# First phase (L0): weight staging spread over idle activation buffers with one load semaphore per weight, relaxed weight waits on the tensor engine, and a reordered vector-engine step in the loop

A Trainium2 kernel in raw Bass, reviewed for correctness before it was run.

## The reference

~~~python
import numpy as np
import jax
import jax.numpy as jnp
def _softmax(x, axis=-1):
    return jax.nn.softmax(x, axis=axis)
def _gelu(x):
    return jax.nn.gelu(x, approximate=True)
def _silu(x):
    return jax.nn.silu(x)
def _sigmoid(x):
    return jax.nn.sigmoid(x)
def _layernorm(x, axis=-1, eps=1e-05):
    m = jnp.mean(x, axis=axis, keepdims=True)
    v = jnp.var(x, axis=axis, keepdims=True)
    return (x - m) / jnp.sqrt(v + eps)
def _scatter_add(tgt, idx, src, axis=0):
    return tgt.at[idx].add(src)
def _segment_sum(src, seg, n):
    return jax.ops.segment_sum(src, seg, n)
kernel_name = 'mk_adj_preln_d2_adj_r2_aa0d4d'
def setup_inputs(seed: int=0):
    np.random.seed(seed)
    _w = jnp.asarray
    def _rec_inputs():
        import jax
        import jax.numpy as jnp
        _gk = jax.random.key(seed)
        x = -0.0004039 + 1 * jax.random.normal(jax.random.fold_in(_gk, 1), (128, 128, 384), jnp.float32)
        _w = (1.0 + jnp.arange(128, dtype=jnp.float32)) ** (-0.5)
        _w = _w / _w.mean()
        _pij = jnp.clip(0.0625 * _w[:, None] * _w[None, :], 0.0, 1.0)
        _a = jax.random.uniform(jax.random.fold_in(_gk, 2), (128, 128, 128)) < _pij
        _af = _a.astype(jnp.float32)
        adj = _af
        return (x, adj)
    x, adj = _rec_inputs()
    def _L0_gnn_setup():
        import jax, jax.numpy as jnp
        import numpy as np
        B, S, H, L = (32, 256, 384, 2)
        def _layer_norm(z, a, b, eps=0.001):
            mu = jnp.mean(z, axis=-1, keepdims=True)
            sigma = jnp.std(z, axis=-1, keepdims=True, ddof=1)
            return (z - mu) / (sigma + eps) * a + b
        key = jax.random.key(seed)
        ks = jax.random.split(key, 6)
        hidden_state = jax.random.normal(ks[0], (B, S, H), dtype=jnp.float32)
        adjacency_matrix = (jax.random.uniform(ks[1], (B, S, S)) < 0.2).astype(jnp.float32)
        W_left = 0.05 * jax.random.normal(ks[2], (L, H, H), dtype=jnp.float32)
        W_right = 0.05 * jax.random.normal(ks[3], (L, H, H), dtype=jnp.float32)
        W_lin = 0.05 * jax.random.normal(ks[4], (L, H, H), dtype=jnp.float32)
        b_lin = jnp.zeros((L, H), dtype=jnp.float32)
        ln_a = jnp.ones((L, H), dtype=jnp.float32)
        ln_b = jnp.zeros((L, H), dtype=jnp.float32)
        return {'hidden_state': hidden_state, 'adjacency_matrix': adjacency_matrix, 'W_left': W_left, 'W_right': W_right, 'W_lin': W_lin, 'b_lin': b_lin, 'ln_a': ln_a, 'ln_b': ln_b}
    _L0_gnn_all = _L0_gnn_setup()
    _L0_gnn_in = {k: v for k, v in _L0_gnn_all.items() if k in ('W_left', 'W_right', 'W_lin', 'b_lin', 'ln_a', 'ln_b')}
    del _L0_gnn_all
    def _L1_gnn_setup():
        import jax, jax.numpy as jnp
        import numpy as np
        B, L, H = (8, 1024, 384)
        LN_EPS = 1e-12
        key = jax.random.key(seed)
        ks = jax.random.split(key, 10)
        hidden_state = jax.random.normal(ks[0], (B, L, H), dtype=jnp.float32)
        adjacency = jax.random.randint(ks[1], (B, L, L), 0, 2).astype(jnp.float32)
        bound = 1.0 / np.sqrt(H)
        W_left = jax.random.normal(ks[2], (H, H), dtype=jnp.float32) * np.sqrt(2.0 / (H + H))
        b_left = jax.random.uniform(ks[3], (H,), minval=-bound, maxval=bound, dtype=jnp.float32)
        W_self = jax.random.normal(ks[4], (H, H), dtype=jnp.float32) * np.sqrt(2.0 / (H + H))
        b_self = jax.random.uniform(ks[5], (H,), minval=-bound, maxval=bound, dtype=jnp.float32)
        W_right = jax.random.normal(ks[6], (H, H), dtype=jnp.float32) * np.sqrt(2.0 / (H + H))
        b_right = jax.random.uniform(ks[7], (H,), minval=-bound, maxval=bound, dtype=jnp.float32)
        gamma = jnp.ones((H,), dtype=jnp.float32)
        beta = jnp.zeros((H,), dtype=jnp.float32)
        return {'hidden_state': hidden_state, 'adjacency': adjacency, 'W_left': W_left, 'b_left': b_left, 'W_self': W_self, 'b_self': b_self, 'W_right': W_right, 'b_right': b_right, 'gamma': gamma, 'beta': beta}
    _L1_gnn_all = _L1_gnn_setup()
    _L1_gnn_in = {k: v for k, v in _L1_gnn_all.items() if k in ('W_left', 'b_left', 'W_self', 'b_self', 'W_right', 'b_right', 'gamma', 'beta')}
    del _L1_gnn_all
    return {'x': x, 'adj': adj, 'L0_gnn_W_left': _L0_gnn_in['W_left'], 'L0_gnn_W_right': _L0_gnn_in['W_right'], 'L0_gnn_W_lin': _L0_gnn_in['W_lin'], 'L0_gnn_b_lin': _L0_gnn_in['b_lin'], 'L0_gnn_ln_a': _L0_gnn_in['ln_a'], 'L0_gnn_ln_b': _L0_gnn_in['ln_b'], 'L1_gnn_W_left': _L1_gnn_in['W_left'], 'L1_gnn_b_left': _L1_gnn_in['b_left'], 'L1_gnn_W_self': _L1_gnn_in['W_self'], 'L1_gnn_b_self': _L1_gnn_in['b_self'], 'L1_gnn_W_right': _L1_gnn_in['W_right'], 'L1_gnn_b_right': _L1_gnn_in['b_right'], 'L1_gnn_gamma': _L1_gnn_in['gamma'], 'L1_gnn_beta': _L1_gnn_in['beta']}
def reference(x, adj, L0_gnn_W_left, L0_gnn_W_right, L0_gnn_W_lin, L0_gnn_b_lin, L0_gnn_ln_a, L0_gnn_ln_b, L1_gnn_W_left, L1_gnn_b_left, L1_gnn_W_self, L1_gnn_b_self, L1_gnn_W_right, L1_gnn_b_right, L1_gnn_gamma, L1_gnn_beta):
    import jax
    import jax.numpy as jnp
    def _L0_gnn_ref(hidden_state, adjacency_matrix, W_left, W_right, W_lin, b_lin, ln_a, ln_b):
        import jax, jax.numpy as jnp
        import numpy as np
        B, S, H, L = (32, 256, 384, 2)
        def _layer_norm(z, a, b, eps=0.001):
            mu = jnp.mean(z, axis=-1, keepdims=True)
            sigma = jnp.std(z, axis=-1, keepdims=True, ddof=1)
            return (z - mu) / (sigma + eps) * a + b
        temper = float(np.sqrt(H))
        adj = adjacency_matrix
        adj_tri = jnp.triu(adj, k=1)
        diag_mask = jnp.triu(adj, k=0) - adj_tri
        h = hidden_state
        for l in range(L):
            m_left = jnp.einsum('bsh,oh->bso', h, W_left[l])
            m_right = jnp.einsum('bsh,oh->bso', h, W_right[l])
            u_left = jnp.einsum('bih,bjh->bij', h, m_left) / temper
            u_right = jnp.einsum('bih,bjh->bij', h, m_right) / temper
            u = u_left * adj_tri + u_left * diag_mask + u_right * jnp.swapaxes(adj_tri, 1, 2)
            delta_exp_u = jnp.exp(u) * adj
            attention = delta_exp_u / (jnp.sum(delta_exp_u, axis=2, keepdims=True) + 1e-10)
            h_lin = jnp.einsum('bsh,oh->bso', h, W_lin[l]) + b_lin[l]
            ctx = jnp.matmul(attention, h_lin)
            h = jax.nn.relu(_layer_norm(ctx, ln_a[l], ln_b[l]))
        return h
    def _L1_gnn_ref(hidden_state, adjacency, W_left, b_left, W_self, b_self, W_right, b_right, gamma, beta):
        import jax, jax.numpy as jnp
        import numpy as np
        B, L, H = (8, 1024, 384)
        LN_EPS = 1e-12
        h = hidden_state
        d = h.shape[-1]
        n = h.shape[1]
        u = jnp.einsum('bld,bmd->blm', h, h) / jnp.sqrt(jnp.asarray(d, h.dtype))
        p = jax.nn.softmax(u, axis=-1)
        delta = p * adjacency
        attn = delta / (jnp.sum(delta, axis=2, keepdims=True) + 1e-10)
        h_left = jnp.einsum('bld,ed->ble', h, W_left) + b_left
        h_self = jnp.einsum('bld,ed->ble', h, W_self) + b_self
        h_right = jnp.einsum('bld,ed->ble', h, W_right) + b_right
        i = jnp.arange(n)[:, None]
        j = jnp.arange(n)[None, :]
        attn_left = jnp.where(j > i, attn, 0.0)
        attn_right = jnp.where(j < i, attn, 0.0)
        diag_a = jnp.diagonal(attn, axis1=1, axis2=2)
        ctx = jnp.einsum('blm,bmd->bld', attn_left, h_left) + diag_a[..., None] * h_self + jnp.einsum('blm,bmd->bld', attn_right, h_right)
        mu = jnp.mean(ctx, axis=-1, keepdims=True)
        var = jnp.mean(jnp.square(ctx - mu), axis=-1, keepdims=True)
        o = (ctx - mu) / jnp.sqrt(var + LN_EPS) * gamma + beta
        return jax.nn.relu(o)
    h = jnp.maximum(_layernorm(x, axis=-1), 0.0)
    x = x + _L0_gnn_ref(h, adj, L0_gnn_W_left, L0_gnn_W_right, L0_gnn_W_lin, L0_gnn_b_lin, L0_gnn_ln_a, L0_gnn_ln_b)
    h = jnp.maximum(_layernorm(x, axis=-1), 0.0)
    x = x + _L1_gnn_ref(h, adj, L1_gnn_W_left, L1_gnn_b_left, L1_gnn_W_self, L1_gnn_b_self, L1_gnn_W_right, L1_gnn_b_right, L1_gnn_gamma, L1_gnn_beta)
    return x
_drawn_inputs = setup_inputs
def setup_inputs(seed=0):
    import zlib
    import numpy as np
    out = dict(_drawn_inputs(seed))
    spreads = {'L0_gnn_b_lin': (0.0, 0.1),
     'L0_gnn_ln_a': (1.0, 0.2),
     'L0_gnn_ln_b': (0.0, 0.1),
     'L1_gnn_gamma': (1.0, 0.2),
     'L1_gnn_beta': (0.0, 0.1)}
    factors = {'L0_gnn_W_right': 4.124,
     'L1_gnn_b_left': 4.995,
     'L1_gnn_b_self': 8.0,
     'L1_gnn_b_right': 3.07}
    for name, (base, spread) in spreads.items():
        noise = np.random.default_rng([zlib.crc32(name.encode()), seed]).standard_normal(out[name].shape)
        drawn = base * np.exp(spread * noise) if base else spread * noise
        out[name] = jnp.asarray(drawn.astype(out[name].dtype))
    for name, factor in factors.items():
        out[name] = (out[name] * factor).astype(out[name].dtype)
    return out
~~~

## The kernel before

This version passed the check below.

Parts that the change does not touch are left out, as marked.

~~~python
from contextlib import ExitStack
import concourse.bass as bass
from concourse import mybir
F32 = mybir.dt.float32
F32R = mybir.dt.float32r
ALU = mybir.AluOpType
ACT = mybir.ActivationFunctionType
AX_X = mybir.AxisListType.X
P = 128
G = 4
A, B = 0, 1
def psum_jobs(order, banks, rounds, extra=0):
    return {job: ((extra + m) % banks, rounds + (extra + m) // banks + 1) for m, job in enumerate(order)}
def l0_phase(nc, x, adj, adj_t, w_left, w_right, w_lin_t, b_lin, ln_cols, ln_a1, ln_b1, x2):
    n_graphs, S, H = x.shape
    groups = n_graphs // G
    KC = H // P
    GS = G * S
    HV = H + 2
    LN_EPS = 1e-5
    SIGMA_EPS = 1e-3
    SUM_EPS = 1e-10
    TEMPER = float(H) ** 0.5
    UNBIAS = H / (H - 1.0)
    NUMBERS = (-0.5, 0.5, -1.0, LN_EPS, UNBIAS, SIGMA_EPS)
    RSQRT, SQRT, RECIP, N_LN_EPS, N_UNBIAS, N_SIGMA_EPS = range(6)
    assert S == P and H % P == 0
    with ExitStack() as ctx:
        def sb(name, shape, dt=F32):
            return ctx.enter_context(nc.sbuf_tensor(name, shape, dt))
        def sem(name):
            return ctx.enter_context(nc.semaphore("l0_" + name))
        def sems(name, n=2):
            return [sem(f"{name}{i}") for i in range(n)]
        w_hi = [[sb(f"w_hi{s}{w}", [P, KC, H], F32R) for w in range(3)] for s in (A, B)]
        w_lo = [[sb(f"w_lo{s}{w}", [P, KC, H], F32R) for w in range(3)] for s in (A, B)]
        bias = sb("bias", [P, 2, H])
        cols = sb("cols", [P, 2, KC])
# ... lines 39 to 42 left out
        num = sb("num", [P, len(NUMBERS), G])
        xin = sb("xin", [P, G, H])
        xres = sb("xres", [P, G, H])
        adj_n = [sb(f"adj_n{s}", [P, G, S]) for s in (A, B)]
        adj_tr = [sb(f"adj_tr{s}", [P, G, S]) for s in (A, B)]
        m_left = [sb(f"m_left{s}", [P, G, S]) for s in (A, B)]
        m_right = [sb(f"m_right{s}", [P, G, S]) for s in (A, B)]
        ht = [sb(f"ht{s}", [P, KC, GS]) for s in (A, B)]
        ht_hi = [sb(f"ht_hi{s}", [P, KC, GS], F32R) for s in (A, B)]
        ht_lo = [sb(f"ht_lo{s}", [P, KC, GS], F32R) for s in (A, B)]
        pt_hi = sb("pt_hi", [P, KC, 2, GS], F32R)
        pt_lo = sb("pt_lo", [P, KC, 2, GS], F32R)
        val = sb("val", [P, G, H])
        val_hi = sb("val_hi", [P, G, HV], F32R)
        val_lo = sb("val_lo", [P, G, HV], F32R)
        um = sb("um", [P, 2, G, S])
        eu = sb("eu", [P, G, S])
        eu_hi = sb("eu_hi", [P, G, S], F32R)
        eu_lo = sb("eu_lo", [P, G, S], F32R)
        c = [sb(f"c{s}", [P, G, HV]) for s in (A, B)]
        rsum = [sb(f"rsum{s}", [P, 2, G]) for s in (A, B)]
        stats = [sb(f"stats{s}", [P, G, 6]) for s in (A, B, 2)]
        mv = [sb(f"mv{s}", [P, G, 2]) for s in (A, B, 2)]
        inv = [sb(f"inv{s}", [P, 4, G]) for s in (A, B, 2)]
        pp = [ctx.enter_context(nc.psum_tensor(f"pp{i}", [P, 512], F32)) for i in range(3)]
        pq = [ctx.enter_context(nc.psum_tensor(f"pq{i}", [P, 512], F32)) for i in range(5)]
        p_full, p_empty = sems("p_full", 3), sems("p_empty", 3)
        q_full, q_empty = sems("q_full", 5), sems("q_empty", 5)
        ident_zero, ident_ready = sem("ident_zero"), sem("ident_ready")
        consts_loaded = sem("consts_loaded")
        consts_set = sem("consts_set")
        w_loaded, w_hi_ready, w_ready = sems("w_loaded"), sem("w_hi_ready"), sem("w_ready")
        x_loaded, xres_loaded, x2_stored = sem("x_loaded"), sem("xres_loaded"), sem("x2_stored")
        adj_loaded = sems("adj_loaded")
        masks_ready = sems("masks_ready")
        z_ready = sems("z_ready")
        ht_lo_ready = sems("ht_lo_ready")
        pt_hi_ready = sems("pt_hi_ready")
        val_hi_ready, val_lo_ready = sems("val_hi_ready"), sems("val_lo_ready")
        scores_summed, exp_ready = sems("scores_summed"), sems("exp_ready")
        e_ready, e_hi_ready, e_lo_ready = sems("e_ready"), sems("e_hi_ready"), sems("e_lo_ready")
        rsum_eps, rsum_ready, c_scaled = sems("rsum_eps"), sems("rsum_ready"), sems("c_scaled")
        bn_ready, mv_ready = sems("bn_ready", 3), sems("mv_ready", 3)
        inv_step, inv_ready = sems("inv_step", 3), sems("inv_ready", 3)
        fin_z, fin_a, fin_b, x2_ready = sem("fin_z"), sem("fin_a"), sem("fin_b"), sem("x2_ready")
        x_g = x.rearrange("(g b) s h -> g s b h", b=G)
        x2_g = x2.rearrange("(g b) s h -> g s b h", b=G)
        adj_g = adj.rearrange("(g b) i j -> g i b j", b=G)
        adj_t_g = adj_t.rearrange("(g b) j i -> g j b i", b=G)
        def jobs(t, a, b, n, f):
            order_p, order_q = [], []
            if a:
                order_p += [("pt", A, j) for j in range(2 * KC)]
            if f:
                order_q += [("ctx", B, i) for i in range(G)]
            if b:
                order_p += [("ht", B, k) for k in range(KC)]
            if a:
                order_q += [("val", A, 0), ("val", A, 1), ("u", A, 0), ("u", A, 1), ("val", A, 2), ("val", A, 3)]
            if b:
                order_p += [("pt", B, j) for j in range(2 * KC)]
            if a:
                order_q += [("ctx", A, i) for i in range(G)]
            if b:
                order_q += [("u", B, 0), ("u", B, 1)] + [("val", B, i) for i in range(G)]
            if n:
                order_p += [("ht", A, k) for k in range(KC)]
            if isinstance(t, int):
                n_a, n_b = min(t, groups) if t > 0 else 0, max(0, min(t - 1, groups))
                n_n, n_f = min(t + 1, groups), max(0, t - 2)
                rounds_q, extra_q = divmod(10 * n_a + 6 * n_b + 4 * n_f, 5)
                return {**psum_jobs(order_p, 3, 2 * n_a + 3 * n_b + n_n),
                        **psum_jobs(order_q, 5, rounds_q, extra_q)}
            return {**psum_jobs(order_p, 3, 6 * t - 2), **psum_jobs(order_q, 5, 4 * t - 3, 1)}
        def bank_of(job, table):
            ring = (pp, p_full, p_empty) if job[0] in ("ht", "pt") else (pq, q_full, q_empty)
            n, use = table[job]
            return ring[0][n], ring[1][n], ring[2][n], use
        def run(engine, iteration):
            def flags(t):
                return 0 <= t < groups, 1 <= t <= groups, -1 <= t < groups - 1, 2 <= t <= groups + 1
            for t in range(-1, 3):
                iteration(t, *flags(t))
            with engine.Fori(3, groups - 1) as t:
                iteration(t, True, True, True, True)
            for t in range(groups - 1, groups + 2):
                iteration(t, *flags(t))
        block = ctx.enter_context(nc.Block())
        @block.sync
        def _(sp):
            def load_x(g):
                sp.dma_start(xin[:], x_g[g]).then_inc(x_loaded, 16)
            def load_adj(s, g):
                sp.dma_start(adj_tr[s][:], adj_t_g[g]).then_inc(adj_loaded[s], 16)
                sp.dma_start(adj_n[s][:], adj_g[g]).then_inc(adj_loaded[s], 16)
            load_x(0)
            sp.dma_start(cols[:], ln_cols).then_inc(consts_loaded, 16)
            sp.dma_start(bias[:], b_lin.partition_broadcast(P)).then_inc(consts_loaded, 16)
            sp.dma_start(a1[:], ln_a1.partition_broadcast(P)).then_inc(consts_loaded, 16)
            sp.dma_start(b1[:], ln_b1.partition_broadcast(P)).then_inc(consts_loaded, 16)
            for n, (s, w) in enumerate((s, w) for s in (A, B) for w in range(3)):
                staging = (val, xres)[n % 2]
                src = (w_left, w_right, w_lin_t)[w][s].rearrange("(k p) n -> p k n", p=P)
                if n >= 2:
                    sp.wait_ge(w_ready, n - 1)
                sp.dma_start(staging[:, 0:KC, :], src).then_inc(w_loaded[n % 2], 16)
            def iteration(t, a, b, n, f):
                at = isinstance(t, int)
                if n and not (at and t < 0):
                    sp.wait_ge(ht_lo_ready[A], KC * (t + 1))
                    load_x(t + 1)
                if a:
                    if not at or t >= 1:
                        sp.wait_ge(e_ready[A], t)
                    load_adj(A, t)
                if b:
                    if not at or t >= 2:
                        sp.wait_ge(e_ready[B], t - 1)
                    load_adj(B, t - 1)
                if f:
                    sp.wait_ge(x2_ready, t - 1)
                    sp.dma_start(x2_g[t - 2], xres[:]).then_inc(x2_stored, 16)
                    sp.wait_ge(x2_stored, 16 * (t - 1))
                if b:
                    if at and t == 1:
                        sp.wait_ge(w_ready, 6)
                    sp.dma_start(xres[:], x_g[t - 1]).then_inc(xres_loaded, 16)
            run(sp, iteration)
        @block.tensor
        def _(pe):
            def open_bank(job, table):
                bank, full, empty, use = bank_of(job, table)
                if not isinstance(use, int) or use > 1:
                    pe.wait_ge(empty, use - 1)
                return bank, full
            def transposes(s, table, src):
                for k in range(KC):
                    bank, full = open_bank(("ht", s, k), table)
                    for i in range(G):
                        mm = pe.transpose(bank[:, i * S:(i + 1) * S], src[:, i, k * P:(k + 1) * P], ident[:])
                    mm.then_inc(full, 1)
            def split_product(out, pairs):
                last = len(pairs) - 1
                for n, ((l_hi, l_lo), (r_hi, r_lo)) in enumerate(pairs):
                    pe.matmul(out, l_hi, r_hi, start=(n == 0), stop=False)
                    pe.matmul(out, l_hi, r_lo, start=False, stop=False)
                    mm = pe.matmul(out, l_lo, r_hi, start=False, stop=(n == last))
                return mm
            def project(s, table):
                for j in range(2 * KC):
# ... lines 193 to 195 left out
                    split_product(bank[:], [
                        ((w_hi[s][w][:, k, cut], w_lo[s][w][:, k, cut]), (ht_hi[s][:, k, :], ht_lo[s][:, k, :]))
                        for k in range(KC)]).then_inc(full, 1)
            def values(s, graphs, table):
                for i in graphs:
                    bank, full = open_bank(("val", s, i), table)
                    cut = slice(i * S, (i + 1) * S)
                    split_product(bank[:, 0:H], [
                        ((ht_hi[s][:, k, cut], ht_lo[s][:, k, cut]), (w_hi[s][2][:, k, :], w_lo[s][2][:, k, :]))
                        for k in range(KC)]).then_inc(full, 1)
            def scores(s, table):
                for half in range(2):
                    bank, full = open_bank(("u", s, half), table)
                    for i in (2 * half, 2 * half + 1):
                        cut = slice(i * S, (i + 1) * S)
                        at = (i % 2) * 2 * S
                        mm = split_product(bank[:, at:at + 2 * S].rearrange("p (w i) -> p w i", w=2), [
                            ((ht_hi[s][:, k, cut], ht_lo[s][:, k, cut]), (pt_hi[:, k, :, cut], pt_lo[:, k, :, cut]))
                            for k in range(KC)])
                    mm.then_inc(full, 1)
            def context(s, g, table):
                pe.wait_ge(e_lo_ready[s], g + 1)
                for i in range(G):
                    pe.wait_ge(val_lo_ready[s], G * g + i + 1)
                    bank, full = open_bank(("ctx", s, i), table)
                    split_product(bank[:, 0:HV], [
                        ((eu_hi[:, i, :], eu_lo[:, i, :]), (val_hi[:, i, :], val_lo[:, i, :]))]).then_inc(full, 1)
            pe.wait_ge(ident_ready, 1)
            def iteration(t, a, b, n, f):
                table = jobs(t, a, b, n, f)
                if isinstance(t, int) and t == 0:
                    pe.wait_ge(w_ready, 3)
                if isinstance(t, int) and t == 1:
                    pe.wait_ge(w_ready, 6)
                if a:
                    pe.wait_ge(ht_lo_ready[A], KC * (t + 1))
                    project(A, table)
                if f:
                    context(B, t - 2, table)
                if b:
                    pe.wait_ge(z_ready[B], t)
                    transposes(B, table, c[A])
                if a:
                    values(A, (0, 1), table)
                    _, _, empty, use = bank_of(("pt", A, 2 * KC - 1), table)
                    pe.wait_ge(empty, use)
                    scores(A, table)
                    values(A, (2, 3), table)
                if b:
                    pe.wait_ge(ht_lo_ready[B], KC * t)
                    project(B, table)
                if a:
                    context(A, t, table)
                if b:
                    _, _, empty, use = bank_of(("pt", B, 2 * KC - 1), table)
                    pe.wait_ge(empty, use)
                    scores(B, table)
                    values(B, (0,), table)
                if n:
                    pe.wait_ge(z_ready[A], t + 2)
                    transposes(A, table, xin)
                if b:
                    values(B, (1, 2, 3), table)
            run(pe, iteration)
        @block.scalar
        def _(act):
            def turned(s, table):
                for k in range(KC):
                    bank, full, empty, use = bank_of(("ht", s, k), table)
                    act.wait_ge(full, use)
                    affine = {} if s == A else {"scale": cols[:, 0, k:k + 1], "bias": cols[:, 1, k:k + 1]}
                    act.activation(ht_hi[s][:, k, :], bank[:], ACT.Relu, **affine)
                    act.activation(ht[s][:, k, :], bank[:], ACT.Relu, **affine).then_inc(empty, 1)
            def pt_high(s, js, table):
                for j in js:
# ... lines 271 to 273 left out
            def val_high(s, graphs, table):
                for i in graphs:
                    _, _, empty, use = bank_of(("val", s, i), table)
                    act.wait_ge(empty, use)
                    act.copy(val_hi[:, i, 0:H], val[:, i, :]).then_inc(val_hi_ready[s], 1)
            def exponential(s, g):
                act.wait_ge(scores_summed[s], g + 1)
# ... lines 281 to 297 left out
            def iteration(t, a, b, n, f):
# ... lines 299 to 301 left out
                if f:
                    if not isinstance(t, int) or t >= 3:
                        act.wait_ge(x2_ready, t - 2)
                    context_out(B, table)
# ... lines 306 to 332 left out
        def _(dve):
            def moments(s, g, src, step):
                for i in range(G):
                    if step is not None:
                        dve.wait_ge(step, G * g + i + 1)
                    bn = dve.bn_stats(stats[s][:, i, :], src[:, i, 0:H])
                bn.then_inc(bn_ready[s], 1)
                dve.wait_ge(consts_set, 1)
# ... lines 341 to 343 left out
                ag.then_inc(mv_ready[s], 1)
            def centre(s, g, src):
                dve.wait_ge(inv_ready[s], g + 1)
                for i in range(G):
                    z = dve.tensor_scalar(src[:, i, 0:H], src[:, i, 0:H], mv[s][:, i, 0:1],
                                          inv[s][:, 3, i:i + 1], ALU.subtract, ALU.mult)
                return z
            def turned_low(s, table):
                for k in range(KC):
                    _, _, empty, use = bank_of(("ht", s, k), table)
                    dve.wait_ge(empty, use)
                    dve.tensor_tensor(ht_lo[s][:, k, :], ht[s][:, k, :], ht_hi[s][:, k, :].bitcast(F32),
                                      ALU.subtract).then_inc(ht_lo_ready[s], 1)
            def pt_low(s, g, js, table):
                for j in js:
                    bank, _, empty, use = bank_of(("pt", s, j), table)
# ... lines 360 to 362 left out
            def values_out(s, graphs, table, free, free_count):
                for i in graphs:
                    bank, full, empty, use = bank_of(("val", s, i), table)
                    dve.wait_ge(full, use)
                    if free is not None:
                        dve.wait_ge(free, free_count + i)
                    dve.tensor_tensor(val[:, i, :], bank[:, 0:H], bias[:, s, :], ALU.add).then_inc(empty, 1)
            def masked(s, g, table):
                dve.wait_ge(masks_ready[s], g + 1)
# ... lines 372 to 374 left out
                    two = slice(2 * half, 2 * half + 2)
                    u = bank[:].rearrange("p (b w i) -> p b w i", b=2, w=2)
                    dve.tensor_tensor(um[:, 0, two, :], u[:, :, 0, :], m_left[s][:, two, :], ALU.mult)
                    dve.tensor_tensor(um[:, 1, two, :], u[:, :, 1, :], m_right[s][:, two, :], ALU.mult).then_inc(empty, 1)
            def e_low(s, g):
                dve.wait_ge(e_hi_ready[s], g + 1)
                dve.tensor_tensor(eu_lo[:], eu[:], eu_hi[:].bitcast(F32), ALU.subtract).then_inc(e_lo_ready[s], 1)
            def inverse_sums(s, g, table):
                _, _, empty, use = bank_of(("ctx", s, G - 1), table)
                dve.wait_ge(empty, use)
                dve.tensor_scalar(rsum[s][:, 0, :], c[s][:, :, H], SUM_EPS, None, ALU.add).then_inc(rsum_eps[s], 1)
                dve.wait_ge(rsum_eps[s], g + 1)
                dve.reciprocal(rsum[s][:, 1, :], rsum[s][:, 0, :]).then_inc(rsum_ready[s], 1)
            for n, number in enumerate(NUMBERS):
                dve.memset(num[:, n, :], number)
            dve.memset(val_hi[:, :, H:H + 1].bitcast(F32), 1.0)
            dve.memset(val_hi[:, :, H + 1:HV].bitcast(F32), 0.0)
            dve.memset(val_lo[:, :, H:HV].bitcast(F32), 0.0).then_inc(consts_set, 1)
            def front(g):
                dve.wait_ge(x_loaded, 16 * (g + 1))
                moments(2, g, xin, None)
            def split_weights(s):
                for w in range(3):
                    n = 3 * s + w
                    staging = (val, xres)[n % 2]
                    dve.wait_ge(w_loaded[n % 2], 16 * (n // 2 + 1))
                    dve.tensor_copy(w_hi[s][w][:], staging[:, 0:KC, :]).then_inc(w_hi_ready, 1)
                    dve.wait_ge(w_hi_ready, n + 1)
                    dve.tensor_tensor(w_lo[s][w][:], staging[:, 0:KC, :], w_hi[s][w][:].bitcast(F32),
                                      ALU.subtract).then_inc(w_ready, 1)
            def iteration(t, a, b, n, f):
                table = jobs(t, a, b, n, f)
                at = isinstance(t, int)
                if at and t == 0:
                    split_weights(A)
                    split_weights(B)
                    dve.wait_ge(consts_loaded, 4 * 16)
                if a:
                    pt_low(A, t, range(0, 2), table)
                if b:
                    centre(A, t - 1, c[A]).then_inc(z_ready[B], 1)
                if a:
                    pt_low(A, t, range(2, 2 * KC), table)
                if f:
                    inverse_sums(B, t - 2, table)
                if b:
                    turned_low(B, table)
                if f:
                    moments(B, t - 2, c[B], c_scaled[B])
                free = (val_lo_ready[B], G * (t - 2) + 1) if not at or t >= 2 else (None, 0)
                if a:
                    values_out(A, (0, 1), table, *free)
                    masked(A, t, table)
                    values_out(A, (2, 3), table, *free)
                if f:
                    centre(B, t - 2, c[B]).then_inc(fin_z, 1)
                if n:
                    front(t + 1)
                if b:
                    pt_low(B, t - 1, range(0, 2), table)
                if a:
                    e_low(A, t)
                if b:
                    pt_low(B, t - 1, range(2, 4), table)
                if n:
                    centre(2, t + 1, xin).then_inc(z_ready[A], 1)
                if b:
                    pt_low(B, t - 1, range(4, 2 * KC), table)
                if a:
                    inverse_sums(A, t, table)
                    moments(A, t, c[A], c_scaled[A])
                free = (val_lo_ready[A], G * t + 1) if not at or t < groups else (val_lo_ready[A], G * (groups - 1) + 1)
                if b:
                    masked(B, t - 1, table)
                    values_out(B, (0,), table, *free)
                if n:
                    turned_low(A, table)
                if b:
                    values_out(B, (1, 2, 3), table, *free)
                    e_low(B, t - 1)
                if f:
                    dve.wait_ge(fin_b, t - 1)
                    dve.wait_ge(xres_loaded, 16 * (t - 1))
                    dve.scalar_tensor_tensor(xres[:], c[B][:, :, 0:H], 0.0, xres[:], ALU.max,
                                             ALU.add).then_inc(x2_ready, 1)
            run(dve, iteration)
        @block.gpsimd
        def _(pool):
            pool.memset(ident[:], 0.0).then_inc(ident_zero, 1)
            pool.wait_ge(ident_zero, 1)
            pool.affine_select(out=ident[:], in_=ident[:], compare_op=ALU.not_equal, fill=1.0, base=0,
                               pattern=[[-1, P]], channel_multiplier=1).then_inc(ident_ready, 1)
# ... lines 467 to 491 left out
            def values_low(s, g, graphs):
                for i in graphs:
                    pool.wait_ge(val_hi_ready[s], G * g + i + 1)
                    pool.tensor_tensor(val_lo[:, i, 0:H], val[:, i, :], val_hi[:, i, 0:H].bitcast(F32),
                                       ALU.subtract).then_inc(val_lo_ready[s], 1)
            def sum_scores(s, g, table):
# ... lines 498 to 537 left out
def l1_phase(nc, x2, adj_t, w_left_t, w_self_t, w_right_t, biases, gamma, beta, out):
    n_graphs, S, H = x2.shape
    groups = n_graphs // G
    KC = H // P
    GS = G * S
    HV = H + 2
    FRONT_EPS = 1e-5
    LN_EPS = 1e-12
    SUM_EPS = 1e-10
    SCALE = 1.0 / float(H) ** 0.5
    NUMBERS = (-0.5, -1.0, FRONT_EPS, LN_EPS)
    RSQRT, NEGATE, N_FRONT_EPS, N_LN_EPS = range(4)
    FRONT, END = 0, 1
    LEFT, RIGHT, SELF = 0, 1, 2
    with ExitStack() as ctx:
        def sb(name, shape, dt=F32):
            return ctx.enter_context(nc.sbuf_tensor("l1_" + name, shape, dt))
        def sem(name):
            return ctx.enter_context(nc.semaphore("l1_" + name))
        def sems(name, n=2):
            return [sem(f"{name}{i}") for i in range(n)]
        w_hi = [sb(f"w_hi{w}", [P, KC, H], F32R) for w in range(3)]
        w_lo = [sb(f"w_lo{w}", [P, KC, H], F32R) for w in range(3)]
        bias = sb("bias", [P, 3, H])
        gam = sb("gam", [P, H])
# ... lines 563 to 565 left out
        xin = sb("xin", [P, G, H])
        xres = sb("xres", [P, G, H])
        adj_tr = sb("adj_tr", [P, G, S])
        m_lr = sb("m_lr", [P, 2, G, S])
        m_self = sb("m_self", [P, G, S])
        ht = sb("ht", [P, KC, GS])
        ht_hi = sb("ht_hi", [P, KC, GS], F32R)
        ht_lo = sb("ht_lo", [P, KC, GS], F32R)
        val = [sb(f"val{w}", [P, G, H]) for w in (LEFT, RIGHT)]
        val_hi = [sb(f"val_hi{w}", [P, G, HV], F32R) for w in (LEFT, RIGHT)]
        val_lo = [sb(f"val_lo{w}", [P, G, HV], F32R) for w in (LEFT, RIGHT)]
# ... lines 577 to 591 left out
        pp = [ctx.enter_context(nc.psum_tensor(f"l1_pp{i}", [P, 512], F32)) for i in range(3)]
        pq = [ctx.enter_context(nc.psum_tensor(f"l1_pq{i}", [P, 512], F32)) for i in range(4)]
        p_full, p_empty = sems("p_full", 3), sems("p_empty", 3)
        q_full, q_empty = sems("q_full", 4), sems("q_empty", 4)
        ident_zero, ident_ready = sem("ident_zero"), sem("ident_ready")
        consts_loaded, consts_set = sem("consts_loaded"), sem("consts_set")
        w_loaded, w_hi_ready, w_ready = sems("w_loaded"), sem("w_hi_ready"), sem("w_ready")
        x_loaded, xres_loaded, adj_loaded = sem("x_loaded"), sem("xres_loaded"), sem("adj_loaded")
        masks_ready = sem("masks_ready")
        bn_ready, mv_ready = sems("bn_ready"), sems("mv_ready")
        inv_step, inv_ready = sems("inv_step"), sems("inv_ready")
        z_ready, ht_lo_ready = sems("z_ready"), sem("ht_lo_ready")
        max_ready, bias_ready = sem("max_ready"), sem("bias_ready")
        diag_masked, diag_ready = sem("diag_masked"), sem("diag_ready")
        et_hi_ready, et_lo_ready = sem("et_hi_ready"), sem("et_lo_ready")
        val_hi_ready, val_lo_ready = sem("val_hi_ready"), sem("val_lo_ready")
        q_ready = sem("q_ready")
        scaled, shifted, out_ready, out_stored = sem("scaled"), sem("shifted"), sem("out_ready"), sem("out_stored")
        x_g = x2.rearrange("(g b) s h -> g s b h", b=G)
        out_g = out.rearrange("(g b) s h -> g s b h", b=G)
        adj_t_g = adj_t.rearrange("(g b) j i -> g j b i", b=G)
        def jobs(t, a, n):
            order_p, order_q = [], []
            if a:
                order_p += [("u", 0), ("et", 0)]
                order_q += [("val", w, i) for w in (LEFT, RIGHT, SELF) for i in range(G)]
            if n:
                order_p += [("ht", k) for k in range(KC)]
            if a:
                order_p += [("ctx", i) for i in range(G)]
            if isinstance(t, int) and t < 0:
                return psum_jobs(order_p, 3, 0)
            return {**psum_jobs(order_p, 3, 3 * t + 1), **psum_jobs(order_q, 4, 3 * t)}
        def bank_of(job, table):
            ring = (pq, q_full, q_empty) if job[0] == "val" else (pp, p_full, p_empty)
            n, use = table[job]
            return ring[0][n], ring[1][n], ring[2][n], use
# ... lines 629 to 640 left out
        def _(sp):
# ... lines 642 to 644 left out
            sp.dma_start(bet[:], beta.partition_broadcast(P)).then_inc(consts_loaded, 16)
            for w, src in enumerate((w_left_t, w_right_t, w_self_t)):
                if w == 2:
                    sp.wait_ge(w_ready, 1)
                sp.dma_start((val[0], val[1])[w % 2][:, 0:KC, :],
                             src.rearrange("(k p) n -> p k n", p=P)).then_inc(w_loaded[w % 2], 16)
            def iteration(t, a, n, f, e_):
                if n and not (isinstance(t, int) and t < 0):
                    sp.wait_ge(ht_lo_ready, KC * (t + 1))
                    sp.dma_start(xin[:], x_g[t + 1]).then_inc(x_loaded, 16)
                if a:
                    if not isinstance(t, int) or t >= 1:
                        sp.wait_ge(masks_ready, t)
                    sp.dma_start(adj_tr[:], adj_t_g[t]).then_inc(adj_loaded, 16)
                if e_:
                    sp.wait_ge(out_ready, t - 1)
                    sp.dma_start(out_g[t - 2], xres[:]).then_inc(out_stored, 16)
                    sp.wait_ge(out_stored, 16 * (t - 1))
                if f:
                    sp.dma_start(xres[:], x_g[t - 1]).then_inc(xres_loaded, 16)
            run(sp, iteration)
        @block.tensor
        def _(pe):
            def open_bank(job, table):
                bank, full, empty, use = bank_of(job, table)
                if not isinstance(use, int) or use > 1:
                    pe.wait_ge(empty, use - 1)
                return bank, full
            def split_product(out_ap, pairs):
                last = len(pairs) - 1
                for n, ((l_hi, l_lo), (r_hi, r_lo)) in enumerate(pairs):
                    pe.matmul(out_ap, l_hi, r_hi, start=(n == 0), stop=False)
                    pe.matmul(out_ap, l_hi, r_lo, start=False, stop=False)
                    mm = pe.matmul(out_ap, l_lo, r_hi, start=False, stop=(n == last))
                return mm
            def scores(table):
                bank, full = open_bank(("u", 0), table)
                for i in range(G):
                    cut = slice(i * S, (i + 1) * S)
                    for k in range(KC):
                        mm = pe.matmul(bank[:, cut], ht[:, k, cut], ht[:, k, cut], start=(k == 0), stop=(k == KC - 1))
                mm.then_inc(full, 1)
            def values(w, table):
                for i in range(G):
                    bank, full = open_bank(("val", w, i), table)
                    cut = slice(i * S, (i + 1) * S)
                    split_product(bank[:, 0:H], [
# ... lines 692 to 694 left out
            def iteration(t, a, n, f, e_):
                table = jobs(t, a, n)
                if a:
                    pe.wait_ge(ht_lo_ready, KC * (t + 1))
                    scores(table)
                    if isinstance(t, int) and t == 0:
                        pe.wait_ge(w_ready, 3)
                    values(LEFT, table)
                    bank, full = open_bank(("et", 0), table)
# ... lines 704 to 727 left out
        def _(act):
            def values_high(w, t, table):
                for i in range(G):
                    _, _, empty, use = bank_of(("val", w, i), table)
                    act.wait_ge(empty, use)
                    act.copy(val_hi[w][:, i, 0:H], val[w][:, i, :]).then_inc(val_hi_ready, 1)
            def centre(n, g, buf, z_buf):
                act.wait_ge(inv_ready[n], g + 1)
# ... lines 736 to 739 left out
            def iteration(t, a, n, f, e_):
# ... lines 741 to 758 left out
                if n:
                    centre(FRONT, t + 1, xin, xin)
                    for k in range(KC):
                        bank, full, empty, use = bank_of(("ht", k), table)
                        act.wait_ge(full, use)
                        act.activation(ht_hi[:, k, :], bank[:], ACT.Relu)
                        act.activation(ht[:, k, :], bank[:], ACT.Relu).then_inc(empty, 1)
            run(act, iteration)
        @block.vector
        def _(dve):
            def moments(n, g, src):
                for i in range(G):
                    bn = dve.bn_stats(stats[n][:, i, :], src[:, i, 0:H])
# ... lines 772 to 777 left out
            def values_out(w, t, table):
                for i in range(G):
# ... lines 780 to 783 left out
                    else:
                        dve.tensor_tensor(val[w][:, i, :], bank[:, 0:H], bias[:, w, :], ALU.add).then_inc(empty, 1)
            for n, number in enumerate(NUMBERS):
                dve.memset(num[:, n, :], number)
# ... lines 788 to 793 left out
            def iteration(t, a, n, f, e_):
                table = jobs(t, a, n)
                if isinstance(t, int) and t == 0:
                    for w in range(3):
                        staging = val[w % 2]
                        dve.wait_ge(w_loaded[w % 2], 16 * (w // 2 + 1))
                        dve.tensor_copy(w_hi[w][:], staging[:, 0:KC, :]).then_inc(w_hi_ready, 1)
                        dve.wait_ge(w_hi_ready, w + 1)
                        dve.tensor_tensor(w_lo[w][:], staging[:, 0:KC, :], w_hi[w][:].bitcast(F32),
                                          ALU.subtract).then_inc(w_ready, 1)
                    dve.wait_ge(consts_loaded, 3 * 16)
                if a:
# ... lines 806 to 811 left out
                if e_:
                    dve.wait_ge(shifted, t - 1)
                    dve.wait_ge(xres_loaded, 16 * (t - 1))
                    dve.scalar_tensor_tensor(xres[:], zc[:], 0.0, xres[:], ALU.max, ALU.add).then_inc(out_ready, 1)
                if f:
                    moments(END, t - 1, c)
# ... lines 818 to 922 left out
def build(nc, x, adj, adj_t, l0_w_left, l0_w_right, l0_w_lin_t, l0_b_lin, l0_ln_cols, l0_ln_a1, l0_ln_b1,
          l1_w_left_t, l1_w_self_t, l1_w_right_t, l1_biases, l1_gamma, l1_beta, out):
    x2 = nc.dram_tensor("x2_scratch", list(x.shape), F32, kind="Internal").ap()
    l0_phase(nc, x, adj, adj_t, l0_w_left, l0_w_right, l0_w_lin_t, l0_b_lin, l0_ln_cols, l0_ln_a1, l0_ln_b1, x2)
    l1_phase(nc, x2, adj_t, l1_w_left_t, l1_w_self_t, l1_w_right_t, l1_biases, l1_gamma, l1_beta, out)
def kernel(**inputs):
# ... lines 929 to 953 left out
    for name, a in laid.items():
        a = np.ascontiguousarray(a)
        arrays[f"in_{name}"] = a
        args.append(nc.dram_tensor(f"in_{name}", a.shape, mybir.dt.from_np(a.dtype), kind="ExternalInput").ap())
    args.append(nc.dram_tensor("out_0", i["x"].shape, mybir.dt.from_np(i["x"].dtype), kind="ExternalOutput").ap())
# ... lines 959 to 962 left out
~~~

## The change

The change shortens the start of the L0 phase. Five of the six weight matrices get a landing buffer that is idle at that time (`val`, `c[A]`, `xres`, `ht[B]`, `c[B]`), so their DMAs no longer wait for one another, and only the sixth reuses `xres`. Each load has its own semaphore. The tensor engine starts projecting once two weights are split and waits for the third only before the value products. In the steady loop the vector engine finishes all remaining `pt_low` pieces for layer B before it centres the next input, so the score products of B can start sooner.

~~~diff
--- before.py
+++ after.py
@@ -63,16 +63,17 @@
         rsum = [sb(f"rsum{s}", [P, 2, G]) for s in (A, B)]
         stats = [sb(f"stats{s}", [P, G, 6]) for s in (A, B, 2)]
         mv = [sb(f"mv{s}", [P, G, 2]) for s in (A, B, 2)]
         inv = [sb(f"inv{s}", [P, 4, G]) for s in (A, B, 2)]
+        staging = [b[:, 0:KC, 0:H] for b in (val, c[A], xres, ht[B], c[B], xres)]
         pp = [ctx.enter_context(nc.psum_tensor(f"pp{i}", [P, 512], F32)) for i in range(3)]
         pq = [ctx.enter_context(nc.psum_tensor(f"pq{i}", [P, 512], F32)) for i in range(5)]
         p_full, p_empty = sems("p_full", 3), sems("p_empty", 3)
         q_full, q_empty = sems("q_full", 5), sems("q_empty", 5)
         ident_zero, ident_ready = sem("ident_zero"), sem("ident_ready")
         consts_loaded = sem("consts_loaded")
         consts_set = sem("consts_set")
-        w_loaded, w_hi_ready, w_ready = sems("w_loaded"), sem("w_hi_ready"), sem("w_ready")
+        w_loaded, w_hi_ready, w_ready = sems("w_loaded", 6), sem("w_hi_ready"), sem("w_ready")
         x_loaded, xres_loaded, x2_stored = sem("x_loaded"), sem("xres_loaded"), sem("x2_stored")
         adj_loaded = sems("adj_loaded")
         masks_ready = sems("masks_ready")
         z_ready = sems("z_ready")
@@ -134,19 +135,20 @@
                 sp.dma_start(xin[:], x_g[g]).then_inc(x_loaded, 16)
             def load_adj(s, g):
                 sp.dma_start(adj_tr[s][:], adj_t_g[g]).then_inc(adj_loaded[s], 16)
                 sp.dma_start(adj_n[s][:], adj_g[g]).then_inc(adj_loaded[s], 16)
+            def load_weights(s, w):
+                src = (w_left, w_right, w_lin_t)[w][s].rearrange("(k p) n -> p k n", p=P)
+                sp.dma_start(staging[3 * s + w], src).then_inc(w_loaded[3 * s + w], 16)
             load_x(0)
+            for w in range(3):
+                load_weights(A, w)
             sp.dma_start(cols[:], ln_cols).then_inc(consts_loaded, 16)
             sp.dma_start(bias[:], b_lin.partition_broadcast(P)).then_inc(consts_loaded, 16)
             sp.dma_start(a1[:], ln_a1.partition_broadcast(P)).then_inc(consts_loaded, 16)
             sp.dma_start(b1[:], ln_b1.partition_broadcast(P)).then_inc(consts_loaded, 16)
-            for n, (s, w) in enumerate((s, w) for s in (A, B) for w in range(3)):
-                staging = (val, xres)[n % 2]
-                src = (w_left, w_right, w_lin_t)[w][s].rearrange("(k p) n -> p k n", p=P)
-                if n >= 2:
-                    sp.wait_ge(w_ready, n - 1)
-                sp.dma_start(staging[:, 0:KC, :], src).then_inc(w_loaded[n % 2], 16)
+            load_weights(B, 0)
+            load_weights(B, 1)
             def iteration(t, a, b, n, f):
                 at = isinstance(t, int)
                 if n and not (at and t < 0):
                     sp.wait_ge(ht_lo_ready[A], KC * (t + 1))
@@ -154,8 +156,11 @@
                 if a:
                     if not at or t >= 1:
                         sp.wait_ge(e_ready[A], t)
                     load_adj(A, t)
+                    if at and t == 0:
+                        sp.wait_ge(w_ready, 3)
+                        load_weights(B, 2)
                 if b:
                     if not at or t >= 2:
                         sp.wait_ge(e_ready[B], t - 1)
                     load_adj(B, t - 1)
@@ -223,9 +228,9 @@
             pe.wait_ge(ident_ready, 1)
             def iteration(t, a, b, n, f):
                 table = jobs(t, a, b, n, f)
                 if isinstance(t, int) and t == 0:
-                    pe.wait_ge(w_ready, 3)
+                    pe.wait_ge(w_ready, 2)
                 if isinstance(t, int) and t == 1:
                     pe.wait_ge(w_ready, 6)
                 if a:
                     pe.wait_ge(ht_lo_ready[A], KC * (t + 1))
@@ -235,8 +240,10 @@
                 if b:
                     pe.wait_ge(z_ready[B], t)
                     transposes(B, table, c[A])
                 if a:
+                    if isinstance(t, int) and t == 0:
+                        pe.wait_ge(w_ready, 3)
                     values(A, (0, 1), table)
                     _, _, empty, use = bank_of(("pt", A, 2 * KC - 1), table)
                     pe.wait_ge(empty, use)
                     scores(A, table)
@@ -395,13 +402,12 @@
                 moments(2, g, xin, None)
             def split_weights(s):
                 for w in range(3):
                     n = 3 * s + w
-                    staging = (val, xres)[n % 2]
-                    dve.wait_ge(w_loaded[n % 2], 16 * (n // 2 + 1))
-                    dve.tensor_copy(w_hi[s][w][:], staging[:, 0:KC, :]).then_inc(w_hi_ready, 1)
+                    dve.wait_ge(w_loaded[n], 16)
+                    dve.tensor_copy(w_hi[s][w][:], staging[n]).then_inc(w_hi_ready, 1)
                     dve.wait_ge(w_hi_ready, n + 1)
-                    dve.tensor_tensor(w_lo[s][w][:], staging[:, 0:KC, :], w_hi[s][w][:].bitcast(F32),
+                    dve.tensor_tensor(w_lo[s][w][:], staging[n], w_hi[s][w][:].bitcast(F32),
                                       ALU.subtract).then_inc(w_ready, 1)
             def iteration(t, a, b, n, f):
                 table = jobs(t, a, b, n, f)
                 at = isinstance(t, int)
@@ -434,13 +440,11 @@
                     pt_low(B, t - 1, range(0, 2), table)
                 if a:
                     e_low(A, t)
                 if b:
-                    pt_low(B, t - 1, range(2, 4), table)
+                    pt_low(B, t - 1, range(2, 2 * KC), table)
                 if n:
                     centre(2, t + 1, xin).then_inc(z_ready[A], 1)
-                if b:
-                    pt_low(B, t - 1, range(4, 2 * KC), table)
                 if a:
                     inverse_sums(A, t, table)
                     moments(A, t, c[A], c_scaled[A])
                 free = (val_lo_ready[A], G * t + 1) if not at or t < groups else (val_lo_ready[A], G * (groups - 1) + 1)
~~~

## The check

The check is the build for the chip, then a run in the instruction-level simulator with its race detector on. The run must end, and the outputs must be finite and agree with the reference within bounds. The ways it can end:

A. it passes
B. a data race: two accesses to the same memory (SBUF, PSUM or DRAM) that nothing orders, a PSUM bank conflict among them
C. a semaphore race: a wait that different increments can meet, or an increment or clear that is not ordered with a wait and can change what the wait sees
D. deadlock or hang: instructions wait on each other for ever, whether the build finds the cycle, the simulator stops, or the run times out
E. NaN or inf turns up in an output or on the way
F. wrong values: finite, but they differ from the reference by more than the check allows
G. a read of memory that was never written or still holds another tile's data, or an access out of bounds
H. the build refuses the kernel: no space, an operand or instruction that the hardware rules do not allow, or a check of the builder such as low-precision accumulation
I. the chip stops the program with an error

## The review, before the run

The riskiest part is reuse of live buffers as landing areas, so each one is traced to its first other user.

**`val` (A0).** The DMA is followed by `dve.wait_ge(w_loaded[n], 16)` and two DVE reads. The next writer is `values_out(A, ...)`, also on DVE. It waits for a bank that PE fills only after `pe.wait_ge(w_ready, 3)`. Safe.

**`c[A]` (A1).** The next writer is the context evacuation of A at t=0. It needs PE's `context(A, 0)`, which follows `w_ready >= 3` in PE order, and A1 is finished at 2. The view `[:, 0:KC, 0:H]` has row pitch 386 and fits `[P, 4, 386]`.

**`xres` (A2, then B2).** SP issues B2 only after `sp.wait_ge(w_ready, 3)`, which the last reader of A2 raises. The x load at t=1 keeps `sp.wait_ge(w_ready, 6)`, so B2 has been read by then.

**`ht[B]` (B0).** The first other write is ACT's `turned(B)` at t=1. That waits for transposes, which PE issues after `w_ready >= 6`. The view takes 384 of 512 columns.

**`c[B]` (B1).** The first other write is `context_out(B)` at t=2, behind the same wait for 6. Nothing shown initialises `c`, and a full evacuation of `HV` columns would need no initialisation. The hidden lines are the only place that could contradict this.

**Semaphore counts.** Each of the six `w_loaded` semaphores gets one increment of 16 and one wait for 16, so no two DMAs in flight share one. `w_ready` rises 1 to 6 on DVE alone, in order. The value 2 therefore means that A0 and A1 have both halves written. `project` has 2·KC = 6 jobs covering left and right weights only. `w_hi[A][2]` is first read in `values(A, (0, 1))`, after the new wait for 3. `consts_loaded` still totals 64, and DVE's wait for it still precedes `bias`. Four more semaphores bring the phase to about 77.

**Start-up deadlock.** DVE at t=0 runs all six splits and needs B2. SP reaches B2 after `ht_lo_ready[A] >= 3`, which DVE's t=-1 `turned_low(A)` supplies, then `load_adj(A, 0)`, then `w_ready >= 3`. That last wait needs only A0 to A2, which were issued at the start. B0 and B1 are issued before the loop. PE, stalled with three full `pt` banks, waits only for DVE to finish the splits. No cycle.

**The loop reorder deserves the least trust.** `centre(2, t + 1, xin)` now follows `pt_low(B, ..., 4..5)`. A cycle needs those pieces to depend on `z_ready[A]`, whose only visible waiter is PE before `transposes(A)`. PE issues `project(B)` earlier.

With three banks, `pt(B,4)` needs `pt(B,1)` empty and `pt(B,5)` needs `pt(B,2)` empty, and DVE frees both first. ACT's `pt_high(B, 4..5)` is hidden, but it cannot follow `turned(A)`. In the ring, `ht(A,1)` and `ht(A,2)` reuse the banks of `pt(B,4)` and `pt(B,5)`, so that order would already have hung the earlier version.

PE's `scores(B)` no longer implies that centring is done. `transposes(A)` still waits for `z_ready[A]`, and the next `moments(2, ...)` stands behind DVE's wait for `x_loaded`, whose load SP issues only after `ht_lo_ready[A]` from DVE's `turned_low(A)`, so `xin`, `mv[2]` and `inv[2]` stay ordered. `pt_lo` slots 4 and 5 are overwritten only after `project(B)`, which PE runs after `scores(A)`.

**Build and numerics.** No new SBUF or PSUM is allocated. All staging views have shape `[128, 3, 384]` and match source and destination. The `staging` name is now a closure with no local assignment left in the SP or DVE code shown. The arithmetic is unchanged.

Chances: A 93%, B 2.5%, C 0.5%, D 2%, E 0.3%, F 0.5%, G 0.4%, H 0.6%, I 0.2%.

Forecast: A

## The result

The version passed the check.

## An earlier try

An earlier version of this change deadlocked:

~~~text
DeadlockException: Deadlock detected!
simulate(): machine quiescent with 41 timeline(s) still parked — deadlock:
  core 0 I-162: parked on DeviceAcquire { device: Engine { engine: PE, component: WAIT_STAGE }, role: OTHER, parts: DeviceParts { mask: 65535, mode: 0 } }
  core 0 I-162: parked on SemWait { wait: SyncWait { sync_type: semaphore, id: 135, ant_name: Some("l0_z_ready0"), wait_mode: sem_ge_imm, wait_value: Some(1), wait_reg: None }, receive_overhead_ns: 29 }
  core 0 I-163: parked on DeviceAcquire { device: Engine { engine: PE, component: WAIT_STAGE }, role: OTHER, parts: DeviceParts { mask: 65535, mode: 0 } }
  core 0 I-164: parked on DeviceAcquire { device: Engine { engine: PE, component: WAIT_STAGE }, role: OTHER, parts: DeviceParts { mask: 65535, mode: 0 } }
  core 0 I-165: parked on DeviceAcquire { device: Engine { engine: PE, component: WAIT_STAGE }, role: OTHER, parts: DeviceParts { mask: 65535, mode: 0 } }
  core 0 I-166: parked on DeviceAcquire { device: Engine { engine: PE, component: WAIT_STAGE }, role: OTHER, parts: DeviceParts { mask: 65535, mode: 0 } }
[cut]
~~~

From that version to this one:

~~~diff
--- before.py
+++ after.py
@@ -58,19 +58,19 @@
         um = sb("um", [P, 2, G, S])
         eu = sb("eu", [P, G, S])
         eu_hi = sb("eu_hi", [P, G, S], F32R)
         eu_lo = sb("eu_lo", [P, G, S], F32R)
         c = [sb(f"c{s}", [P, G, HV]) for s in (A, B)]
         rsum = [sb(f"rsum{s}", [P, 2, G]) for s in (A, B)]
         stats = [sb(f"stats{s}", [P, G, 6]) for s in (A, B, 2)]
         mv = [sb(f"mv{s}", [P, G, 2]) for s in (A, B, 2)]
         inv = [sb(f"inv{s}", [P, 4, G]) for s in (A, B, 2)]
-        staging = [b[:, 0:KC, 0:H] for b in (val, xres, c[A], c[B], ht[B])]
+        staging = [b[:, 0:KC, 0:H] for b in (val, c[A], xres, ht[B], c[B], xres)]
         pp = [ctx.enter_context(nc.psum_tensor(f"pp{i}", [P, 512], F32)) for i in range(3)]
         pq = [ctx.enter_context(nc.psum_tensor(f"pq{i}", [P, 512], F32)) for i in range(5)]
         p_full, p_empty = sems("p_full", 3), sems("p_empty", 3)
         q_full, q_empty = sems("q_full", 5), sems("q_empty", 5)
         ident_zero, ident_ready = sem("ident_zero"), sem("ident_ready")
         consts_loaded = sem("consts_loaded")
         consts_set = sem("consts_set")
         w_loaded, w_hi_ready, w_ready = sems("w_loaded", 6), sem("w_hi_ready"), sem("w_ready")
         x_loaded, xres_loaded, x2_stored = sem("x_loaded"), sem("xres_loaded"), sem("x2_stored")
@@ -130,37 +130,42 @@
                 iteration(t, *flags(t))
         block = ctx.enter_context(nc.Block())
         @block.sync
         def _(sp):
             def load_x(g):
                 sp.dma_start(xin[:], x_g[g]).then_inc(x_loaded, 16)
             def load_adj(s, g):
                 sp.dma_start(adj_tr[s][:], adj_t_g[g]).then_inc(adj_loaded[s], 16)
                 sp.dma_start(adj_n[s][:], adj_g[g]).then_inc(adj_loaded[s], 16)
+            def load_weights(s, w):
+                src = (w_left, w_right, w_lin_t)[w][s].rearrange("(k p) n -> p k n", p=P)
+                sp.dma_start(staging[3 * s + w], src).then_inc(w_loaded[3 * s + w], 16)
             load_x(0)
-            for n, (s, w) in enumerate((s, w) for s in (A, B) for w in range(3)):
-                src = (w_left, w_right, w_lin_t)[w][s].rearrange("(k p) n -> p k n", p=P)
-                if n == 5:
-                    sp.wait_ge(w_ready, 1)
-                sp.dma_start(staging[n % 5], src).then_inc(w_loaded[n], 16)
+            for w in range(3):
+                load_weights(A, w)
             sp.dma_start(cols[:], ln_cols).then_inc(consts_loaded, 16)
             sp.dma_start(bias[:], b_lin.partition_broadcast(P)).then_inc(consts_loaded, 16)
             sp.dma_start(a1[:], ln_a1.partition_broadcast(P)).then_inc(consts_loaded, 16)
             sp.dma_start(b1[:], ln_b1.partition_broadcast(P)).then_inc(consts_loaded, 16)
+            load_weights(B, 0)
+            load_weights(B, 1)
             def iteration(t, a, b, n, f):
                 at = isinstance(t, int)
                 if n and not (at and t < 0):
                     sp.wait_ge(ht_lo_ready[A], KC * (t + 1))
                     load_x(t + 1)
                 if a:
                     if not at or t >= 1:
                         sp.wait_ge(e_ready[A], t)
                     load_adj(A, t)
+                    if at and t == 0:
+                        sp.wait_ge(w_ready, 3)
+                        load_weights(B, 2)
                 if b:
                     if not at or t >= 2:
                         sp.wait_ge(e_ready[B], t - 1)
                     load_adj(B, t - 1)
                 if f:
                     sp.wait_ge(x2_ready, t - 1)
                     sp.dma_start(x2_g[t - 2], xres[:]).then_inc(x2_stored, 16)
                     sp.wait_ge(x2_stored, 16 * (t - 1))
                 if b:
@@ -393,21 +398,21 @@
             dve.memset(val_hi[:, :, H + 1:HV].bitcast(F32), 0.0)
             dve.memset(val_lo[:, :, H:HV].bitcast(F32), 0.0).then_inc(consts_set, 1)
             def front(g):
                 dve.wait_ge(x_loaded, 16 * (g + 1))
                 moments(2, g, xin, None)
             def split_weights(s):
                 for w in range(3):
                     n = 3 * s + w
                     dve.wait_ge(w_loaded[n], 16)
-                    dve.tensor_copy(w_hi[s][w][:], staging[n % 5]).then_inc(w_hi_ready, 1)
+                    dve.tensor_copy(w_hi[s][w][:], staging[n]).then_inc(w_hi_ready, 1)
                     dve.wait_ge(w_hi_ready, n + 1)
-                    dve.tensor_tensor(w_lo[s][w][:], staging[n % 5], w_hi[s][w][:].bitcast(F32),
+                    dve.tensor_tensor(w_lo[s][w][:], staging[n], w_hi[s][w][:].bitcast(F32),
                                       ALU.subtract).then_inc(w_ready, 1)
             def iteration(t, a, b, n, f):
                 table = jobs(t, a, b, n, f)
                 at = isinstance(t, int)
                 if at and t == 0:
                     split_weights(A)
                     split_weights(B)
                     dve.wait_ge(consts_loaded, 4 * 16)
                 if a:
~~~

## Which parts matter

Each of these was run through the same check:

- the change without its part at lines 399 to 442 (from `staging = (val, xres)[n % 2]`) of the kernel before: deadlocked ("DeadlockException: Deadlock detected! / simulate(): machine quiescent with 72 timeline(s) still parked — deadlock: /   core 0 I-2002: parked on SemWait { wait: SyncWait { sync_type: semaphore, id: 100, ant_name: Some("l0_p_full0"), wait_mode: sem_ge_imm, wait_value: Some(3), wait_reg: None }, receive_overhead_ns: 8 }")

## Why

**Order of loads on SP.** This is where the earlier try failed. In it SP issued `load_x(0)` and five weight loads. Next came `if n == 5:` with `sp.wait_ge(w_ready, 1)`, and only after that the four constant loads.

In DVE's code, trip t=-1 has `front(0)` and then `centre(2, t + 1, xin).then_inc(z_ready[A], 1)`. `split_weights(A)`, the first source of `w_ready`, stands later, at t=0. PE's wait is `pe.wait_ge(z_ready[A], t + 2)`, which is 1 only at t=-1, and the tool shows `l0_z_ready0` parked at 1. So DVE had not finished its t=-1 centring.

Of the visible waits before that point, `x_loaded` was served by the first DMA and `consts_set` by DVE's own memsets. That leaves `dve.wait_ge(inv_ready[s], g + 1)`, which the DVE code shown never raises. The kernel before also waited on `w_ready` before any adjacency load, and passed. What the earlier try newly put behind that wait was the constants. The likely cycle is:

- an inverse step in left-out lines, or something before it on its engine, waits for `consts_loaded`;
- SP, which must issue the constants, waits for `w_ready`;
- DVE, which must raise `w_ready`, waits for that inverse step.

The waiter on `consts_loaded` is inferred, because the message is cut and the line is left out.

In the version that passed, no SP wait stands before the constants. The wait for B2 sits at t=0, after `load_adj(A, t)`, and asks for `w_ready` 3. Of the weight loads that value needs only A0 to A2, and these, the first x load and the constants are all issued before any SP wait.

**One semaphore per load.** Each `w_loaded[n]` gets one increment of 16 and is met by `dve.wait_ge(w_loaded[n], 16)`. The run without the DVE part kept six semaphores but restored `16 * (n // 2 + 1)` on `w_loaded[n % 2]`. At n=2 DVE then waits for 32 on `w_loaded[0]`, which only ever reaches 16, so `w_ready` stops at 2.

PE still passes its wait for 2 and fills pt(A,0) to pt(A,2). To open pt(A,3) it needs bank 0 empty at 2, and that waits on DVE's `pt_low(A, ...)`, which follows the splits in DVE's code. In the t=0 table the rounds value is 1, so pt(A,3) is bank 0, use 3. This matches the parked `l0_p_full0` at 3. `pt_low` discards `full`, so the waiter is most likely ACT's `pt_high`.

**Landing buffers.**
- `val` is rewritten by DVE's `values_out(A, ...)`, behind a bank that PE fills after `w_ready` 3.
- `c[A]` is rewritten after `context(A, 0)`, which follows the same wait.
- `xres` takes B2 only after `sp.wait_ge(w_ready, 3)`, and x rows only after `sp.wait_ge(w_ready, 6)`.
- `ht[B]` and `c[B]` are rewritten only after PE's wait for 6 at t=1.

Lowering SP's 3 to 2 would let B2 land on A2 before it is split (not run).

**PE's weaker wait.** `w_ready` 2 covers the left and right weights. The third is first used in `values(A, (0, 1), table)`, after the new wait for 3. Without that wait the order of `w_hi[A][2]` and `w_lo[A][2]` would rest on the bank ring alone: PE opens pt(A,3) only after DVE's `pt_low(A, ...)`, which stands after all six splits in DVE's code (not run).

**Loop reorder.** `pt_low(B, ..., 4..5)` now precedes the increment of `z_ready[A]`. PE issues `project(B)` before it waits for that semaphore, so no new cycle closes.

**Not settled.** The part left out joins the semaphore change, the landing buffers that DVE reads and the loop reorder, and the count alone explains its hang. No run of the reorder by itself is shown. No timing is shown, so the gain in speed is open.

## On a chip

No chip run is shown. The Trainium skill's page "DMA: Bandwidth & Descriptors" reports stale reads on trn2 when two DMAs in flight share a semaphore, and the code gives each weight load its own and waits for its full 16. Whether the earlier loads and the weaker PE wait save time on a chip rests on nothing shown.

## The review in hindsight

The forecast was right. Two steps decided it. The first was tracing each landing buffer to its next writer and naming the `w_ready` value that stands between. The second was the start-up walk showing that SP reaches `load_weights(B, 2)` with `w_ready` 3, which needs only loads already issued. The argument about the loop also holds: `ht(A,1)` and `ht(A,2)` reuse the banks of pt(B,4) and pt(B,5), so a late `pt_high` would have hung the old version too.

There is one real gap. For the constants the review says that "`consts_loaded` still totals 64, and DVE's wait for it still precedes `bias`". That settles the count and one consumer, not when the loads are issued. The earlier try points to a wait on the constants in or before the t=-1 trip, in left-out lines. The visible SP code would have closed the point in one sentence: only `load_x(0)` and three weight loads stand before the constants, with no wait among them.

The loop reorder was named as deserving the least trust. The start-up order on SP, where the earlier try hung, deserved at least as much.

## What to carry to other kernels

When loads are moved on a queue that also waits, list everything issued behind each wait and ask whether the engine that must satisfy that wait needs any of it first, through other engines too. When one shared load semaphore becomes one per load, change every wait threshold with it: a leftover cumulative count above that one load's increment is never reached. When an idle activation buffer becomes a landing area, name its next writer and the semaphore value that proves the landed data has been read.
